# A change to a kernel

A Trainium2 kernel in raw Bass. Each change is traced through the code before it is run; then its result is given, and at the end why.

## The inputs

From the reference program:

~~~python
kernel_name = 'mk_conv_seq_d2_conv_nchw256_r4_ece2c6'
_drawn_inputs = setup_inputs
def setup_inputs(seed: int=0):
    np.random.seed(seed)
    _w = jnp.asarray
    def _rec_inputs():
        import jax
        import jax.numpy as jnp
        _gk = jax.random.key(seed)
        x = -0.000125 + 0.9999 * jax.random.normal(jax.random.fold_in(_gk, 1), (32, 64, 16, 16), jnp.float32)
        return x
    x = _rec_inputs()
    def _L0_conv_setup():
        import jax, jax.numpy as jnp
        from jax import lax
        import numpy as np
        key = jax.random.key(seed)
        k1, k2, k3 = jax.random.split(key, 3)
        B, C, H, W = (32, 64, 16, 16)
        KC, KS = (5, 5)
        x = jax.random.normal(k1, (B, C, H, W), dtype=jnp.float32)
        w_c = jax.random.normal(k2, (1, 1, KC), dtype=jnp.float32) * 0.3
        w_s = jax.random.normal(k3, (1, 2, KS, KS), dtype=jnp.float32) * 0.2
        return {'x': x, 'w_c': w_c, 'w_s': w_s}
    _L0_conv_all = _L0_conv_setup()
    _L0_conv_in = {k: v for k, v in _L0_conv_all.items() if k in ('w_c', 'w_s')}
    del _L0_conv_all
    def _L1_conv_setup():
        import math
        import jax, jax.numpy as jnp
        import numpy as np
        CHANNELS = 64
        NUM_HEADS = 4
        GROUPS = 32
        EPS = 1e-05
        key = jax.random.key(seed)
        ks = jax.random.split(key, 7)
        b, c, h, w = (8, CHANNELS, 48, 48)
        return {'x': jax.random.normal(ks[0], (b, c, h, w), dtype=jnp.float32), 'gn_w': jax.random.uniform(ks[1], (c,), dtype=jnp.float32), 'gn_b': jax.random.normal(ks[2], (c,), dtype=jnp.float32) * 0.02, 'qkv_w': jax.random.normal(ks[3], (3 * c, c), dtype=jnp.float32) * (1.0 / math.sqrt(c)), 'qkv_b': jax.random.normal(ks[4], (3 * c,), dtype=jnp.float32) * 0.02, 'proj_w': jax.random.normal(ks[5], (c, c), dtype=jnp.float32) * (1.0 / math.sqrt(c)), 'proj_b': jax.random.normal(ks[6], (c,), dtype=jnp.float32) * 0.02}
    _L1_conv_all = _L1_conv_setup()
    _L1_conv_in = {k: v for k, v in _L1_conv_all.items() if k in ('gn_w', 'gn_b', 'qkv_w', 'qkv_b', 'proj_w', 'proj_b')}
    del _L1_conv_all
    return {'x': x, 'L0_conv_w_c': _L0_conv_in['w_c'], 'L0_conv_w_s': _L0_conv_in['w_s'], 'L1_conv_gn_w': _L1_conv_in['gn_w'], 'L1_conv_gn_b': _L1_conv_in['gn_b'], 'L1_conv_qkv_w': _L1_conv_in['qkv_w'], 'L1_conv_qkv_b': _L1_conv_in['qkv_b'], 'L1_conv_proj_w': _L1_conv_in['proj_w'], 'L1_conv_proj_b': _L1_conv_in['proj_b']}
def setup_inputs(seed=0):
    import zlib
    import numpy as np
    out = dict(_drawn_inputs(seed))
    spreads = {}
    factors = {'L0_conv_w_c': 6.445,
     'L0_conv_w_s': 15.909,
     'L1_conv_gn_b': 2.963,
     'L1_conv_qkv_b': 3.23,
     'L1_conv_proj_b': 2.797}
    for name, (base, spread) in spreads.items():
        noise = np.random.default_rng([zlib.crc32(name.encode()), seed]).standard_normal(out[name].shape)
        drawn = base * np.exp(spread * noise) if base else spread * noise
        out[name] = jnp.asarray(drawn.astype(out[name].dtype))
    for name, factor in factors.items():
        out[name] = (out[name] * factor).astype(out[name].dtype)
    return out
~~~

## The kernel

This version passes the check below.

~~~python
from contextlib import ExitStack
import concourse.bass as bass
from concourse import mybir
F32 = mybir.dt.float32
BF16 = mybir.dt.bfloat16
ALU = mybir.AluOpType
ACT = mybir.ActivationFunctionType
AX = mybir.AxisListType
P = 128
IMAGES, C, SIDE = 32, 64, 16
N = SIDE * SIDE
PAIRS = IMAGES // 2
HEADS, HD = 4, 16
TILES = N // P
KS = 5
GROUP = 4
GROUPS = PAIRS // GROUP
SLOTS = 6
KQ = SLOTS * HD
UNITS = 2 * HEADS
RING = 3
EPS = 1e-5
GN = 8
SCALE = float(HD) ** -0.5
KPAD = SIDE * (SIDE + KS - 1)
C_IDENT, C_BAND, C_DX, C_GROUP, C_MEAN = 0, 128, 768, 848, 976
C_END = 978
def program(nc, x, w_rows, vecs, w_all, consts, out):
    ctx = ExitStack()
    with ctx:
        def sb(name, shape, dt=F32):
            return ctx.enter_context(nc.sbuf_tensor(name, shape, dt))
        def sem(name):
            return ctx.enter_context(nc.semaphore(name))
        bank = [ctx.enter_context(nc.psum_tensor(f"bank{i}", [P, 512], F32)) for i in range(8)]
        parts_dram = nc.dram_tensor("parts_dram", [RING, 3, 2, HD, HEADS * 2 * N], BF16).ap()
        gate_dram = nc.dram_tensor("gate_dram", [IMAGES, N], F32).ap()
        xall = sb("xall", [P, PAIRS, N])
        ycall = sb("ycall", [P, PAIRS, N])
        gate = sb("gate", [P, PAIRS, N])
        con = sb("con", [P, C_END])
        wall = sb("wall", [P, 448])
        vec = sb("vec", [P, 5])
        wrow = sb("wrow", [P, KS + 2 * KS * KS])
        ident = con[:, C_IDENT:C_IDENT + P]
        groupavg = con[:, C_GROUP:C_GROUP + P]
        identb = sb("identb", [P, P], BF16)
        ysum = sb("ysum", [P, PAIRS])
        ytap = sb("ytap", [P, GROUPS, KS, GROUP])
        yscale = sb("yscale", [P, PAIRS])
        bandprod = sb("bandprod", [P, 2 * KS * SIDE * KS])
        bandrow = sb("bandrow", [P, 2, KS * SIDE])
        toep = sb("toep", [P, 2, TILES, KPAD])
        maps = sb("maps", [P, TILES, 2, IMAGES])
        gate_s = sb("gate_s", [IMAGES, N])
        pbias = sb("pbias", [P, 1])
        bn6 = sb("bn6", [P, 6])
        mv = sb("mv", [P, 2])
        gmv = sb("gmv", [P, 2])
        negvar = sb("negvar", [P, 1])
        vareps = sb("vareps", [P, 1])
        gna = sb("gna", [P, 1])
        gnb = sb("gnb", [P, 1])
        xn = sb("xn", [P, RING, N])
        z32 = sb("z32", [P, 2 * N])
        rest = sb("rest", [P, 2 * N])
        parts = sb("parts", [P, RING, 3, 2 * N], BF16)
        qs = sb("qs", [P, RING, HEADS, 2, N], BF16)
        ks = sb("ks", [P, RING, HEADS, 2, N], BF16)
        negmax = sb("negmax", [P, RING, HEADS, 2, TILES], BF16)
        maxrow = sb("maxrow", [16, RING, P], BF16)
        pt = sb("pt", [P, UNITS, TILES, N])
        vs = sb("vs", [P, RING, TILES, 2, HEADS, 2 * HD])
        rstd = sb("rstd", [P, 1])
        mhalf = sb("mhalf", [P, 1])
        otok = sb("otok", [P, 2 * N // 32, 32])
        orec = sb("orec", [P, 2 * N // 32])
        onorm = sb("onorm", [P, 2 * N])
        yo = sb("yo", [P, RING, N])
        outb = sb("outb", [P, RING, N])
        b_qk, b_v, b_p, w_gn, b_gn = (vec[:, i:i + 1] for i in range(5))
        w_qk = [wall[:, a * P:(a + 1) * P] for a in range(2)]
        w_v = wall[:, 256:384]
        w_p = wall[:, 384:448]
        s_bank = [bank[0], bank[1]]
        st_bank = [bank[2], bank[3]]
        o_bank = bank[4]
        z_bank = bank[5]
        v_psum = bank[6][:, 0:256]
        mt_psum = bank[6][0:16, 320:384].bitcast(BF16)
        y_psum = bank[7][:, 0:256]
        gs_psum = bank[7][:, 0:2]
        rows_in, con_in, wall_in, vec_in = sem("rows_in"), sem("con_in"), sem("wall_in"), sem("vec_in")
        x_in = [sem(f"x_in{g}") for g in range(GROUPS)]
        mhalf_ready = sem("mhalf_ready")
        identb_ready, fixed_ready = sem("identb_ready"), sem("fixed_ready")
        ysum_ready, ytap_ready, yconv_ready, ys_ready = sem("ysum_ready"), sem("ytap_ready"), sem("yconv_ready"), sem("ys_ready")
        yc_ready, yt_ready, cmax_done, avg_ready, maps_ready = sem("yc_ready"), sem("yt_ready"), sem("cmax_done"), sem("avg_ready"), sem("maps_ready")
        prod_ready, band_ready, toep_zero, toep_in = sem("prod_ready"), sem("band_ready"), sem("toep_zero"), sem("toep_in")
        sconv_ready, gate_ready, gate_out = sem("sconv_ready"), sem("gate_ready"), sem("gate_out")
        gate_in = [sem(f"gate_in{g}") for g in range(GROUPS)]
        pb_ready, pbias_ready = sem("pb_ready"), sem("pbias_ready")
        u_ready, x1_ready = sem("u_ready"), sem("x1_ready")
        gn_step = sem("gn_step")
        gs_ready, xn_ready = sem("gs_ready"), sem("xn_ready")
        z_ready, v_ready = sem("z_ready"), sem("v_ready")
        p1_ready, z32_ready = sem("p1_ready"), sem("z32_ready")
        split_step = sem("split_step")
        parts_out, stack_in = sem("parts_out"), [sem(f"stack_in{r}") for r in range(RING)]
        s_ready, max_done = sem("s_ready"), sem("max_done")
        mt_ready, mrow_ready, mrow_in = sem("mt_ready"), sem("mrow_ready"), sem("mrow_in")
        st_ready, exp_done = sem("st_ready"), sem("exp_done")
        vs_ready, pv_done = sem("vs_ready"), sem("pv_done")
        norm_step, y_ready = sem("norm_step"), sem("y_ready")
        rstd_ready = sem("rstd_ready")
        yo_ready, out_ready = sem("yo_ready"), sem("out_ready")
        stored = [sem(f"stored{r}") for r in range(RING)]
        def wait(eng, semaphore, value):
            if not isinstance(value, int) or value > 0:
                eng.wait_ge(semaphore, value)
        def at(t, p):
            return t[:, p, :] if isinstance(p, int) else t[:, bass.ds(p, 1), :].rearrange("p a n -> p (a n)")
        AHEAD = 4
        LOOP_FROM, LOOP_TO = 3, 12
        def pipeline(eng, turn):
            def peeled(turns):
                for k in turns:
                    turn(k, lambda d, k=k: (k + d) % RING, lambda d, k=k: 0 <= k + d < PAIRS,
                         lambda d, k=k: (k + d) // RING + 1)
            peeled(range(-AHEAD, LOOP_FROM))
            with eng.Fori(LOOP_FROM // RING, LOOP_TO // RING, 1) as laps:
                for j in range(RING):
                    turn(laps * RING + j, lambda d, j=j: (j + d) % RING, lambda d: True,
                         lambda d, j=j: laps + ((j + d) // RING + 1))
            peeled(range(LOOP_TO, PAIRS + 1))
        block = ctx.enter_context(nc.Block())
        @block.sync
        def _(sp):
            sp.dma_start(xall[:, 0:GROUP, :], x[0:2 * GROUP].rearrange("(g i) c n -> (i c) g n", i=2)).then_inc(x_in[0], 16)
            sp.dma_start(wrow[:, :], w_rows.partition_broadcast(P)).then_inc(rows_in, 16)
            sp.dma_start(con[:, :], consts).then_inc(con_in, 16)
            for g in range(1, GROUPS):
                sp.dma_start(xall[:, g * GROUP:(g + 1) * GROUP, :],
                             x[2 * g * GROUP:2 * (g + 1) * GROUP].rearrange("(g i) c n -> (i c) g n", i=2)).then_inc(x_in[g], 16)
            sp.wait_ge(toep_zero, 1)
            sp.wait_ge(band_ready, 1)
            for t in range(TILES):
                for y in range(SIDE // TILES):
                    r = slice(SIDE * y, SIDE * (y + 1))
                    col = (SIDE // TILES * t + y) * SIDE
                    sp.dma_start(toep[r, :, t, col:col + KS * SIDE], bandrow[r, :, :]).then_inc(toep_in, 16)
            sp.dma_start(wall[:, :], w_all).then_inc(wall_in, 16)
            sp.dma_start(vec[:, :], vecs).then_inc(vec_in, 16)
            sp.wait_ge(gate_ready, 1)
            sp.dma_start(gate_dram, gate_s[:, :]).then_inc(gate_out, 16)
            sp.wait_ge(gate_out, 16)
            for g in range(GROUPS):
                for a in range(2):
                    src = gate_dram[2 * g * GROUP:2 * (g + 1) * GROUP, :].rearrange("(q i) n -> i q n", i=2)[a]
                    sp.dma_start(gate[C * a:C * (a + 1), g * GROUP:(g + 1) * GROUP, :],
                                 src.unsqueeze(0).broadcast_to([C, GROUP, N])).then_inc(gate_in[g], 16)
            def turn(k, slot, has, lap):
                if has(2):
                    r = slot(2)
                    wait(sp, parts_out, 16 * (k + 3))
                    for first, q_parts, k_parts in ((0, (0, 1, 2), (0, 0, 0)), (3, (0, 1), (1, 1)), (5, (0,), (2,))):
                        m = len(q_parts)
                        rows = slice(first * HD, (first + m) * HD)
                        src_q = parts_dram[r, 0:m, 0, :, :].rearrange("s d n -> d s n")
                        src_k = parts_dram[r, k_parts[0], 1, :, :].unsqueeze(1).broadcast_to([HD, m, HEADS * 2 * N])
                        sp.dma_start(qs[rows, r, :, :, :].rearrange("p h a n -> p (h a n)"), src_q).then_inc(stack_in[r], 16)
                        sp.dma_start(ks[rows, r, :, :, :].rearrange("p h a n -> p (h a n)"), src_k).then_inc(stack_in[r], 16)
                if has(-1):
                    wait(sp, out_ready, k)
                    if isinstance(k, int):
                        dst = out[2 * (k - 1):2 * k].rearrange("i c n -> (i c) n")
                    else:
                        dst = out[bass.ds(2 * (k - 1), 2)].rearrange("i c n -> (i c) n")
                    sp.dma_start(dst, outb[:, slot(-1), :]).then_inc(stored[slot(-1)], 16)
                if has(1):
                    wait(sp, mrow_ready, k + 2)
                    sp.dma_start(qs[KQ:KQ + 1, slot(1), :, :, :].rearrange("p h a (t n) -> p (h a t) n", t=TILES),
                                 maxrow[:, slot(1), :]).then_inc(mrow_in, 16)
                if has(3):
                    r = slot(3)
                    wait(sp, split_step, 3 * (k + 4))
                    sp.dma_start(parts_dram[r].rearrange("s g d (h n) -> (g d h) s n", h=HEADS), parts[:, r, :, :]).then_inc(parts_out, 16)
            pipeline(sp, turn)
            for r in range(RING):
                sp.wait_ge(stored[r], 16 * len(range(r, PAIRS, RING)))
        @block.gpsimd
        def _(pool):
            nc.gpsimd.memset(toep[:, :, :, :], 0.0).then_inc(toep_zero, 1)
            nc.gpsimd.memset(mhalf[:, :], -0.5).then_inc(mhalf_ready, 1)
            pool.wait_ge(mhalf_ready, 1)
            nc.gpsimd.memset(vs[:, :, :, :, :, :].rearrange("p r t a h d -> p (r t a h) d")[:, :, HD:2 * HD], 1.0).then_inc(fixed_ready, 1)
            pool.wait_ge(fixed_ready, 1)
            nc.gpsimd.memset(ks[KQ:KQ + 1, :, :, :, :], 1.0).then_inc(fixed_ready, 1)
            pool.wait_ge(fixed_ready, 2)
            def turn(k, slot, has, lap):
                if has(-1):
                    wait(pool, yo_ready, k)
                    wait(pool, stored[slot(-1)], (lap(-1) - 1) * 16)
                    nc.gpsimd.tensor_tensor(outb[:, slot(-1), :], yo[:, slot(-1), :], at(xall, k - 1), ALU.add).then_inc(out_ready, 1)
                r = slot(3)
                if has(3):
                    wait(pool, p1_ready, k + 4)
                    wait(pool, z32_ready, k + 4)
                    nc.gpsimd.tensor_tensor(rest[:, :], z32[:, :], parts[:, r, 0, :], ALU.subtract).then_inc(split_step, 1)
                    wait(pool, split_step, 3 * (k + 3) + 1)
                if has(4):
                    for g in [(k + 4) // GROUP] if isinstance(k, int) else range(1, GROUPS):
                        pool.wait_ge(gate_in[g], 32)
                    nc.gpsimd.tensor_tensor(at(ycall, k + 4), at(ycall, k + 4), at(gate, k + 4), ALU.mult).then_inc(u_ready, 1)
                if has(3):
                    nc.gpsimd.tensor_scalar(parts[:, r, 1, :], rest[:, :], 1.0, 0.0, ALU.mult, ALU.add).then_inc(split_step, 1)
                if has(4):
                    pool.wait_ge(u_ready, k + 5)
                    nc.gpsimd.tensor_tensor(at(xall, k + 4), at(ycall, k + 4), at(xall, k + 4), ALU.add).then_inc(x1_ready, 1)
                if has(3):
                    wait(pool, split_step, 3 * (k + 3) + 2)
                    nc.gpsimd.tensor_tensor(parts[:, r, 2, :], rest[:, :], parts[:, r, 1, :], ALU.subtract).then_inc(split_step, 1)
                if has(4):
                    wait(pool, gn_step, GN * (k + 4) + 6)
                    nc.gpsimd.tensor_tensor(rstd[:, :], vareps[:, :], mhalf[:, :], ALU.pow).then_inc(rstd_ready, 1)
            pipeline(pool, turn)
        @block.scalar
        def _(act):
            act.wait_ge(con_in, 16)
            nc.scalar.copy(identb[:, :], ident).then_inc(identb_ready, 1)
            for g in range(GROUPS):
                act.wait_ge(yconv_ready, g + 1)
                nc.scalar.activation(yscale[:, g * GROUP:(g + 1) * GROUP], bank[2][:, g * GROUP:(g + 1) * GROUP],
                                     ACT.Copy, scale=1.0 / N).then_inc(ys_ready, 1)
                act.wait_ge(ys_ready, g + 1)
                for p in range(g * GROUP, (g + 1) * GROUP):
                    nc.scalar.activation(ycall[:, p, :], xall[:, p, :], ACT.Sigmoid,
                                         scale=yscale[:, p:p + 1]).then_inc(yc_ready, 1)
            act.wait_ge(sconv_ready, 1)
            nc.scalar.activation(gate_s[:, :], bank[4][0:IMAGES, 0:N], ACT.Sigmoid).then_inc(gate_ready, 1)
            def turn(k, slot, has, lap):
                def exps(u0, u1):
                    for u in range(u0, u1):
                        wait(act, st_ready, UNITS * k + u + 1)
                        if u % HEADS == 0:
                            wait(act, pv_done, 2 * (k - 1) + u // HEADS + 1)
                        nc.scalar.activation(pt[:, u, :, :].rearrange("p t n -> p (t n)"), st_bank[u % 2][:, :], ACT.Exp,
                                             scale=SCALE).then_inc(exp_done, 1)
                if has(0):
                    exps(0, 4)
                if has(3):
                    wait(act, z_ready, k + 4)
                    wait(act, parts_out, 16 * (k + 1))
                    nc.scalar.activation(parts[:, slot(3), 0, :], z_bank[:, :], ACT.Identity, bias=b_qk).then_inc(p1_ready, 1)
                    wait(act, split_step, 3 * (k + 2) + 1)
                    nc.scalar.activation(z32[:, :], z_bank[:, :], ACT.Identity, bias=b_qk).then_inc(z32_ready, 1)
                if has(0):
                    exps(4, 6)
                if has(1):
                    wait(act, v_ready, k + 2)
                    wait(act, pv_done, 2 * (k - 1))
                    nc.scalar.copy(vs[:, slot(1), :, :, :, :].rearrange("p t a h d -> p (t a h) d")[:, :, 0:HD],
                                   v_psum.rearrange("p (g d) -> p g d", d=HD)).then_inc(vs_ready, 1)
                if has(-1):
                    wait(act, y_ready, k)
                    nc.scalar.activation(yo[:, slot(-1), :], y_psum, ACT.Identity, bias=pbias[:, 0:1]).then_inc(yo_ready, 1)
                if has(0):
                    exps(6, 8)
                if has(1):
                    wait(act, mt_ready, k + 2)
                    wait(act, mrow_in, 16 * (k - 1))
                    nc.scalar.copy(maxrow[:, slot(1), :], mt_psum).then_inc(mrow_ready, 1)
            act.wait_ge(pbias_ready, 1)
            pipeline(act, turn)
        @block.vector
        def _(dve):
            def ysums(g):
                dve.wait_ge(x_in[g], 16)
                nc.vector.tensor_reduce(ysum[:, g * GROUP:(g + 1) * GROUP], xall[:, g * GROUP:(g + 1) * GROUP, :],
                                        AX.X, ALU.add).then_inc(ysum_ready, 1)
                dve.wait_ge(ysum_ready, g + 1)
                dve.wait_ge(rows_in, 16)
                taps = wrow[:, 0:KS].unsqueeze(2).broadcast_to([P, KS, GROUP])
                sums = ysum[:, g * GROUP:(g + 1) * GROUP].unsqueeze(1).broadcast_to([P, KS, GROUP])
                nc.vector.tensor_tensor(ytap[:, g, :, :], taps, sums, ALU.mult).then_inc(ytap_ready, 1)
            ysums(0)
            dve.wait_ge(con_in, 16)
            rows = 2 * KS
            dx_mask = con[:, C_DX:C_DX + SIDE * KS].rearrange("p (x d) -> p x d", d=KS).unsqueeze(1).broadcast_to([P, rows, SIDE, KS])
            dx_w = wrow[:, KS:KS + rows * KS].rearrange("p (r d) -> p r d", d=KS).unsqueeze(2).broadcast_to([P, rows, SIDE, KS])
            nc.vector.tensor_tensor(bandprod[:, :].rearrange("p (r x d) -> p r x d", r=rows, d=KS), dx_mask, dx_w,
                                    ALU.mult).then_inc(prod_ready, 1)
            dve.wait_ge(prod_ready, 1)
            nc.vector.tensor_reduce(bandrow[:, :, :].rearrange("p m n -> p (m n)"),
                                    bandprod[:, :].rearrange("p (n d) -> p n d", d=KS), AX.X, ALU.add).then_inc(band_ready, 1)
            for g in range(GROUPS):
                if g + 1 < GROUPS:
                    ysums(g + 1)
                for p in range(g * GROUP, (g + 1) * GROUP):
                    dve.wait_ge(yt_ready, p + 1)
                    nc.vector.tensor_reduce(maps[:, :, 1, 2 * p:2 * p + 2],
                                            bank[p % 2][:, 0:256].rearrange("p (t i c) -> p t i c", t=TILES, c=C),
                                            AX.X, ALU.max).then_inc(cmax_done, 1)
            dve.wait_ge(avg_ready, 1)
            nc.vector.tensor_copy(maps[:, :, 0, :].rearrange("p t (q i) -> p q t i", i=2),
                                  bank[3][:, 0:64].rearrange("p (q t i) -> p q t i", t=TILES, i=2)).then_inc(maps_ready, 1)
            dve.wait_ge(pb_ready, 1)
            dve.wait_ge(vec_in, 16)
            nc.vector.tensor_tensor(pbias[:, :], bank[5][:, 0:1], b_p, ALU.add).then_inc(pbias_ready, 1)
            def turn(k, slot, has, lap):
                p = k + 4
                x1 = at(xall, p) if has(4) else None
                def gn(i):
                    if i == 0:
                        wait(dve, x1_ready, p + 1)
                        op = nc.vector.bn_stats(bn6[:, :], x1)
                    else:
                        if i > 1:
                            wait(dve, gn_step, GN * p + i)
                        if i == 1:
                            op = nc.vector.bn_aggr(mv[:, :], bn6[:, :])
                        elif i == 2:
                            op = nc.vector.scalar_tensor_tensor(mv[:, 1:2], mv[:, 0:1], mv[:, 0:1], mv[:, 1:2], ALU.mult, ALU.add)
                        elif i == 3:
                            wait(dve, gs_ready, p + 1)
                            op = nc.vector.tensor_copy(gmv[:, :], gs_psum)
                        elif i == 4:
                            op = nc.vector.scalar_tensor_tensor(negvar[:, :], gmv[:, 0:1], gmv[:, 0:1], gmv[:, 1:2], ALU.mult, ALU.subtract)
                        else:
                            op = nc.vector.tensor_scalar(vareps[:, :], negvar[:, :], -1.0, EPS, ALU.mult, ALU.add)
                    op.then_inc(gn_step, 1)
                def gn_finish(i):
                    if i == 0:
                        wait(dve, rstd_ready, k + 4)
                        nc.vector.tensor_tensor(gna[:, :], rstd[:, :], w_gn, ALU.mult).then_inc(gn_step, 1)
                    elif i == 1:
                        wait(dve, gn_step, GN * (k + 3) + 7)
                        nc.vector.scalar_tensor_tensor(gnb[:, :], gmv[:, 0:1], gna[:, 0:1], b_gn, ALU.mult, ALU.subtract).then_inc(gn_step, 1)
                    else:
                        wait(dve, gn_step, GN * (k + 4))
                        wait(dve, v_ready, k + 1)
                        wait(dve, z_ready, k + 1)
                        nc.vector.tensor_scalar(xn[:, slot(3), :], at(xall, k + 3), gna[:, 0:1], gnb[:, 0:1], ALU.mult, ALU.subtract).then_inc(xn_ready, 1)
                def norm(i):
                    if i == 0:
                        wait(dve, pv_done, 2 * k)
                        op = nc.vector.transpose(otok[:, :, :].rearrange("p b c -> p (b c)"), o_bank[:, :])
                    else:
                        wait(dve, norm_step, 4 * (k - 1) + i)
                        if i == 1:
                            op = nc.vector.reciprocal(orec[:, :], otok[:, :, HD])
                        elif i == 2:
                            op = nc.vector.tensor_tensor(otok[:, :, 0:HD], otok[:, :, 0:HD],
                                                         orec[:, :].unsqueeze(2).broadcast_to([P, 2 * N // 32, HD]), ALU.mult)
                        else:
                            wait(dve, y_ready, k - 1)
                            op = nc.vector.transpose(onorm[:, :], otok[:, :, :].rearrange("p b c -> p (b c)"))
                    op.then_inc(norm_step, 1)
                def rowmax(u):
                    wait(dve, s_ready, UNITS * (k + 1) + u + 1)
                    if u == 0:
                        wait(dve, mt_ready, k - 1)
                    nc.vector.tensor_reduce(negmax[:, slot(1), u % HEADS, u // HEADS, :],
                                            s_bank[u % 2][:, :].rearrange("p (t n) -> p t n", t=TILES),
                                            AX.X, ALU.max, negate=True).then_inc(max_done, 1)
                for u in range(UNITS):
                    if has(4) and u == 5:
                        wait(dve, gn_step, GN * p + 1)
                    if has(1):
                        rowmax(u)
                    if has(-1) and u < 4:
                        norm(u)
                    if has(3) and u in (1, 2, 3):
                        gn_finish(u - 1)
                    if has(4) and u in (4, 5, 6):
                        gn(u - 4)
                if has(4):
                    for i in range(3, 6):
                        gn(i)
            pipeline(dve, turn)
        @block.tensor
        def _(pe):
            pe.wait_ge(con_in, 16)
            for g in range(GROUPS):
                pe.wait_ge(ytap_ready, g + 1)
                for d in range(KS):
                    mm = pe.matmul(bank[2][:, g * GROUP:(g + 1) * GROUP], con[:, C_BAND + d * P:C_BAND + (d + 1) * P],
                                   ytap[:, g, d, :], start=(d == 0), stop=(d == KS - 1))
                mm.then_inc(yconv_ready, 1)
                for p in range(g * GROUP, (g + 1) * GROUP):
                    pe.wait_ge(yc_ready, p + 1)
                    if p >= 2:
                        pe.wait_ge(cmax_done, p - 1)
                    for t in range(TILES):
                        mm = pe.transpose(bank[p % 2][:, t * P:(t + 1) * P], ycall[:, p, t * P:(t + 1) * P], ident)
                    mm.then_inc(yt_ready, 1)
                    for t in range(TILES):
                        c = 4 * p + 2 * t
                        mm = pe.matmul(bank[3][:, c:c + 2], ycall[:, p, t * P:(t + 1) * P], con[:, C_MEAN:C_MEAN + 2],
                                       start=True, stop=True)
            mm.then_inc(avg_ready, 1)
            pe.wait_ge(wall_in, 16)
            pe.wait_ge(vec_in, 16)
            for a in range(2):
                mm = pe.matmul(bank[5][64 * a:64 * a + 64, 0:1], w_p, b_v, start=True, stop=True)
            mm.then_inc(pb_ready, 1)
            pe.wait_ge(maps_ready, 1)
            pe.wait_ge(cmax_done, PAIRS)
            pe.wait_ge(toep_in, 16 * SIDE)
            for t in range(TILES):
                for m in range(2):
                    mm = pe.matmul(bank[4][0:IMAGES, 0:N], maps[:, t, m, :], toep[:, m, t, 2 * SIDE:2 * SIDE + N],
                                   start=(t == 0 and m == 0), stop=(t == TILES - 1 and m == 1))
            mm.then_inc(sconv_ready, 1)
            pe.wait_ge(identb_ready, 1)
            pe.wait_ge(fixed_ready, 2)
            pe.wait_ge(gate_ready, 1)
            pe.wait_ge(pbias_ready, 1)
            def turn(k, slot, has, lap):
                last = k + 3 if not isinstance(k, int) else min(k + 3, PAIRS - 1)
                gn_copied = GN * last + 4
                def st(u):
                    a, h = u // HEADS, u % HEADS
                    wait(pe, exp_done, UNITS * k + u - 1)
                    if u == 0:
                        wait(pe, mrow_in, 16 * (k + 1))
                    for t in range(TILES):
                        mm = pe.matmul(st_bank[u % 2][:, t * N:(t + 1) * N], ks[0:KQ + 1, slot(0), h, a, t * P:(t + 1) * P],
                                       qs[0:KQ + 1, slot(0), h, a, :], start=True, stop=True)
                    mm.then_inc(st_ready, 1)
                def s(u):
                    a, h = u // HEADS, u % HEADS
                    wait(pe, max_done, UNITS * (k + 1) + u - 1)
                    if u == 0:
                        wait(pe, stack_in[slot(1)], lap(1) * 96)
                    for t in range(TILES):
                        mm = pe.matmul(s_bank[u % 2][:, t * N:(t + 1) * N], qs[0:KQ, slot(1), h, a, t * P:(t + 1) * P],
                                       ks[0:KQ, slot(1), h, a, :], start=True, stop=True)
                    mm.then_inc(s_ready, 1)
                def pv(a):
                    wait(pe, exp_done, UNITS * k + HEADS * (a + 1))
                    if a == 0:
                        wait(pe, norm_step, 4 * (k - 1) + 1)
                        wait(pe, vs_ready, k + 1)
                    for t in range(TILES):
                        for h in range(HEADS):
                            mm = pe.matmul(o_bank[32 * h:32 * h + 32, a * N:(a + 1) * N], vs[:, slot(0), t, a, h, :],
                                           pt[:, HEADS * a + h, t, :], start=(t == 0), stop=(t == TILES - 1))
                    mm.then_inc(pv_done, 1)
                def qk():
                    wait(pe, xn_ready, k + 4)
                    wait(pe, z32_ready, k + 3)
                    for a in range(2):
                        mm = pe.matmul(z_bank[:, a * N:(a + 1) * N], w_qk[a], xn[:, slot(3), :], start=True, stop=True)
                    mm.then_inc(z_ready, 1)
                def v():
                    wait(pe, mrow_ready, k + 1)
                    wait(pe, xn_ready, k + 2)
                    for t in range(TILES):
                        mm = pe.matmul(v_psum[:, t * P:(t + 1) * P], xn[:, slot(1), t * P:(t + 1) * P], w_v, start=True, stop=True)
                    mm.then_inc(v_ready, 1)
                def proj():
                    wait(pe, norm_step, 4 * k)
                    wait(pe, gn_step, gn_copied)
                    for a in range(2):
                        mm = pe.matmul(y_psum[64 * a:64 * a + 64, :], w_p, onorm[:, a * N:(a + 1) * N], start=True, stop=True)
                    mm.then_inc(y_ready, 1)
                def groupstats():
                    wait(pe, gn_step, GN * (k + 4) + 3)
                    wait(pe, yo_ready, k)
                    mm = pe.matmul(gs_psum, groupavg, mv[:, :], start=True, stop=True)
                    mm.then_inc(gs_ready, 1)
                def maxt():
                    wait(pe, max_done, UNITS * (k + 2))
                    wait(pe, vs_ready, k + 2)
                    mm = pe.transpose(mt_psum, negmax[:, slot(1), :, :, :].rearrange("p h a t -> p (h a t)"), identb[:, :])
                    mm.then_inc(mt_ready, 1)
                for u in range(UNITS):
                    if has(0):
                        st(u)
                    if has(1):
                        s(u)
                    if u == 3 and has(3):
                        qk()
                    if u == 2 and has(1):
                        v()
                    if u == 5 and has(-1):
                        proj()
                    if u == 4 and has(0):
                        pv(0)
                if has(1):
                    maxt()
                if has(4):
                    groupstats()
                if has(0):
                    pv(1)
            pipeline(pe, turn)
def constants():
    import numpy as np
    c = np.zeros((P, C_END), np.float32)
    i, j = np.arange(P)[:, None], np.arange(P)[None, :]
    c[:, C_IDENT:C_IDENT + P] = i == j
    for d in range(KS):
        c[:, C_BAND + d * P:C_BAND + (d + 1) * P] = (i // C == j // C) & (i - j + KS // 2 == d)
    xp, d = np.arange(SIDE)[:, None], np.arange(KS)[None, :]
    for r in range(P):
        c[r, C_DX:C_DX + SIDE * KS] = (r % SIDE - xp + KS // 2 == d).reshape(-1)
    c[:, C_GROUP:C_GROUP + P] = 0.5 * (i // 2 == j // 2)
    c[:, C_MEAN:C_MEAN + 2] = (i // C == np.arange(2)[None, :]) / C
    return c
def kernel(x, L0_conv_w_c, L0_conv_w_s, L1_conv_gn_w, L1_conv_gn_b, L1_conv_qkv_w, L1_conv_qkv_b, L1_conv_proj_w, L1_conv_proj_b):
    import numpy as np
    import concourse.bacc as bacc
    from concourse.bass_utils import run_bass_kernel_spmd
    x, w_c, w_s, gn_w, gn_b, qkv_w, qkv_b, proj_w, proj_b = (np.asarray(a) for a in (
        x, L0_conv_w_c, L0_conv_w_s, L1_conv_gn_w, L1_conv_gn_b, L1_conv_qkv_w, L1_conv_qkv_b, L1_conv_proj_w, L1_conv_proj_b))
    w_rows = np.concatenate([w_c.reshape(-1), w_s[0, :, ::-1, :].reshape(-1)])
    qk = qkv_w[:2 * C].reshape(2, HEADS, HD, C).transpose(3, 0, 2, 1).reshape(C, 2 * C)
    w_all = np.zeros((P, 448), np.float32)
    w_all[0:C, 0:128] = qk
    w_all[C:P, 128:256] = qk
    w_all[0:C, 256:320] = qkv_w[2 * C:].T
    w_all[C:P, 320:384] = qkv_w[2 * C:].T
    vecs = np.zeros((P, 5), np.float32)
    vecs[:, 0] = qkv_b[:2 * C].reshape(2, HEADS, HD).transpose(0, 2, 1).reshape(-1)
    for h in range(HEADS):
        w_all[32 * h:32 * h + HD, 384:448] = proj_w[:, h * HD:(h + 1) * HD].T
        vecs[32 * h:32 * h + HD, 1] = qkv_b[2 * C + h * HD:2 * C + (h + 1) * HD]
    for i, v in ((2, proj_b), (3, gn_w), (4, gn_b)):
        vecs[0:C, i] = v
        vecs[C:P, i] = v
    arrays = {"x": x.reshape(IMAGES, C, N), "w_rows": w_rows, "vecs": vecs, "w_all": w_all, "consts": constants()}
    nc = bacc.Bacc("TRN2", target_bir_lowering=False, num_devices=1)
    args = [nc.dram_tensor(n, list(a.shape), F32, kind="ExternalInput").ap() for n, a in arrays.items()]
    out = nc.dram_tensor("out", [IMAGES, C, N], F32, kind="ExternalOutput").ap()
    program(nc, *args, out)
    r = run_bass_kernel_spmd(nc, [{n: np.ascontiguousarray(a) for n, a in arrays.items()}], core_ids=[0])
    return r.results[0]["out"].reshape(IMAGES, C, SIDE, SIDE)
~~~

## The check

Each version is built for the chip and then run in the instruction-level simulator with its race detector on. The run must end, and the outputs must be finite and agree with the reference within bounds. A version can fail by a data race, a semaphore race, a deadlock, NaN or inf, wrong values, a read of memory that it has not written, or a refusal by the build. The simulator fills memory that was never written with NaN and refuses most reads of bytes that still belong to an earlier tile.

## Change 1, to the kernel above

~~~diff
--- before.py
+++ after.py
@@ -73,11 +73,10 @@
         vs = sb("vs", [P, RING, TILES, 2, HEADS, 2 * HD])
         rstd = sb("rstd", [P, 1])
         mhalf = sb("mhalf", [P, 1])
-        otok = sb("otok", [P, 2 * N // 32, 32])
+        o_tok = sb("otok", [P, 2 * N // 32, 32])
         orec = sb("orec", [P, 2 * N // 32])
         onorm = sb("onorm", [P, 2 * N])
         yo = sb("yo", [P, RING, N])
-        outb = sb("outb", [P, RING, N])
         b_qk, b_v, b_p, w_gn, b_gn = (vec[:, i:i + 1] for i in range(5))
         w_qk = [wall[:, a * P:(a + 1) * P] for a in range(2)]
         w_v = wall[:, 256:384]
@@ -114,25 +113,25 @@
         norm_step, y_ready = sem("norm_step"), sem("y_ready")
         rstd_ready = sem("rstd_ready")
         yo_ready, out_ready = sem("yo_ready"), sem("out_ready")
-        stored = [sem(f"stored{r}") for r in range(RING)]
+        stored = sem("stored")
         def wait(eng, semaphore, value):
             if not isinstance(value, int) or value > 0:
                 eng.wait_ge(semaphore, value)
         def at(t, p):
             return t[:, p, :] if isinstance(p, int) else t[:, bass.ds(p, 1), :].rearrange("p a n -> p (a n)")
-        AHEAD = 4
-        LOOP_FROM, LOOP_TO = 3, 12
+        AHEAD, BEHIND = 5, 2
+        LOOP_FROM, LOOP_TO = 2, 11
         def pipeline(eng, turn):
             def peeled(turns):
                 for k in turns:
                     turn(k, lambda d, k=k: (k + d) % RING, lambda d, k=k: 0 <= k + d < PAIRS,
                          lambda d, k=k: (k + d) // RING + 1)
             peeled(range(-AHEAD, LOOP_FROM))
-            with eng.Fori(LOOP_FROM // RING, LOOP_TO // RING, 1) as laps:
-                for j in range(RING):
+            with eng.Fori(0, (LOOP_TO - LOOP_FROM) // RING, 1) as laps:
+                for j in range(LOOP_FROM, LOOP_FROM + RING):
                     turn(laps * RING + j, lambda d, j=j: (j + d) % RING, lambda d: True,
                          lambda d, j=j: laps + ((j + d) // RING + 1))
-            peeled(range(LOOP_TO, PAIRS + 1))
+            peeled(range(LOOP_TO, PAIRS + BEHIND))
         block = ctx.enter_context(nc.Block())
         @block.sync
         def _(sp):
@@ -170,13 +169,13 @@
                         src_k = parts_dram[r, k_parts[0], 1, :, :].unsqueeze(1).broadcast_to([HD, m, HEADS * 2 * N])
                         sp.dma_start(qs[rows, r, :, :, :].rearrange("p h a n -> p (h a n)"), src_q).then_inc(stack_in[r], 16)
                         sp.dma_start(ks[rows, r, :, :, :].rearrange("p h a n -> p (h a n)"), src_k).then_inc(stack_in[r], 16)
-                if has(-1):
-                    wait(sp, out_ready, k)
+                if has(-2):
+                    wait(sp, out_ready, k - 1)
                     if isinstance(k, int):
-                        dst = out[2 * (k - 1):2 * k].rearrange("i c n -> (i c) n")
+                        dst = out[2 * (k - 2):2 * (k - 1)].rearrange("i c n -> (i c) n")
                     else:
-                        dst = out[bass.ds(2 * (k - 1), 2)].rearrange("i c n -> (i c) n")
-                    sp.dma_start(dst, outb[:, slot(-1), :]).then_inc(stored[slot(-1)], 16)
+                        dst = out[bass.ds(2 * (k - 2), 2)].rearrange("i c n -> (i c) n")
+                    sp.dma_start(dst, at(xall, k - 2)).then_inc(stored, 16)
                 if has(1):
                     wait(sp, mrow_ready, k + 2)
                     sp.dma_start(qs[KQ:KQ + 1, slot(1), :, :, :].rearrange("p h a (t n) -> p (h a t) n", t=TILES),
@@ -186,8 +185,7 @@
                     wait(sp, split_step, 3 * (k + 4))
                     sp.dma_start(parts_dram[r].rearrange("s g d (h n) -> (g d h) s n", h=HEADS), parts[:, r, :, :]).then_inc(parts_out, 16)
             pipeline(sp, turn)
-            for r in range(RING):
-                sp.wait_ge(stored[r], 16 * len(range(r, PAIRS, RING)))
+            sp.wait_ge(stored, 16 * PAIRS)
         @block.gpsimd
         def _(pool):
             nc.gpsimd.memset(toep[:, :, :, :], 0.0).then_inc(toep_zero, 1)
@@ -198,31 +196,29 @@
             nc.gpsimd.memset(ks[KQ:KQ + 1, :, :, :, :], 1.0).then_inc(fixed_ready, 1)
             pool.wait_ge(fixed_ready, 2)
             def turn(k, slot, has, lap):
-                if has(-1):
-                    wait(pool, yo_ready, k)
-                    wait(pool, stored[slot(-1)], (lap(-1) - 1) * 16)
-                    nc.gpsimd.tensor_tensor(outb[:, slot(-1), :], yo[:, slot(-1), :], at(xall, k - 1), ALU.add).then_inc(out_ready, 1)
+                if has(5):
+                    for g in [(k + 5) // GROUP] if isinstance(k, int) else range(1, GROUPS):
+                        pool.wait_ge(gate_in[g], 32)
+                    nc.gpsimd.tensor_tensor(at(ycall, k + 5), at(ycall, k + 5), at(gate, k + 5), ALU.mult).then_inc(u_ready, 1)
+                    pool.wait_ge(u_ready, k + 6)
+                    nc.gpsimd.tensor_tensor(at(xall, k + 5), at(ycall, k + 5), at(xall, k + 5), ALU.add).then_inc(x1_ready, 1)
+                if has(4):
+                    wait(pool, gn_step, GN * (k + 4) + 6)
+                    nc.gpsimd.tensor_tensor(rstd[:, :], vareps[:, :], mhalf[:, :], ALU.pow).then_inc(rstd_ready, 1)
                 r = slot(3)
                 if has(3):
                     wait(pool, p1_ready, k + 4)
                     wait(pool, z32_ready, k + 4)
+                    wait(pool, split_step, 3 * (k + 3))
                     nc.gpsimd.tensor_tensor(rest[:, :], z32[:, :], parts[:, r, 0, :], ALU.subtract).then_inc(split_step, 1)
                     wait(pool, split_step, 3 * (k + 3) + 1)
-                if has(4):
-                    for g in [(k + 4) // GROUP] if isinstance(k, int) else range(1, GROUPS):
-                        pool.wait_ge(gate_in[g], 32)
-                    nc.gpsimd.tensor_tensor(at(ycall, k + 4), at(ycall, k + 4), at(gate, k + 4), ALU.mult).then_inc(u_ready, 1)
+                if has(-2):
+                    wait(pool, yo_ready, k - 1)
+                    nc.gpsimd.tensor_tensor(at(xall, k - 2), yo[:, slot(-2), :], at(xall, k - 2), ALU.add).then_inc(out_ready, 1)
                 if has(3):
                     nc.gpsimd.tensor_scalar(parts[:, r, 1, :], rest[:, :], 1.0, 0.0, ALU.mult, ALU.add).then_inc(split_step, 1)
-                if has(4):
-                    pool.wait_ge(u_ready, k + 5)
-                    nc.gpsimd.tensor_tensor(at(xall, k + 4), at(ycall, k + 4), at(xall, k + 4), ALU.add).then_inc(x1_ready, 1)
-                if has(3):
                     wait(pool, split_step, 3 * (k + 3) + 2)
                     nc.gpsimd.tensor_tensor(parts[:, r, 2, :], rest[:, :], parts[:, r, 1, :], ALU.subtract).then_inc(split_step, 1)
-                if has(4):
-                    wait(pool, gn_step, GN * (k + 4) + 6)
-                    nc.gpsimd.tensor_tensor(rstd[:, :], vareps[:, :], mhalf[:, :], ALU.pow).then_inc(rstd_ready, 1)
             pipeline(pool, turn)
         @block.scalar
         def _(act):
@@ -247,7 +243,7 @@
                         nc.scalar.activation(pt[:, u, :, :].rearrange("p t n -> p (t n)"), st_bank[u % 2][:, :], ACT.Exp,
                                              scale=SCALE).then_inc(exp_done, 1)
                 if has(0):
-                    exps(0, 4)
+                    exps(0, 2)
                 if has(3):
                     wait(act, z_ready, k + 4)
                     wait(act, parts_out, 16 * (k + 1))
@@ -255,21 +251,24 @@
                     wait(act, split_step, 3 * (k + 2) + 1)
                     nc.scalar.activation(z32[:, :], z_bank[:, :], ACT.Identity, bias=b_qk).then_inc(z32_ready, 1)
                 if has(0):
-                    exps(4, 6)
+                    exps(2, 5)
                 if has(1):
                     wait(act, v_ready, k + 2)
-                    wait(act, pv_done, 2 * (k - 1))
                     nc.scalar.copy(vs[:, slot(1), :, :, :, :].rearrange("p t a h d -> p (t a h) d")[:, :, 0:HD],
                                    v_psum.rearrange("p (g d) -> p g d", d=HD)).then_inc(vs_ready, 1)
-                if has(-1):
-                    wait(act, y_ready, k)
-                    nc.scalar.activation(yo[:, slot(-1), :], y_psum, ACT.Identity, bias=pbias[:, 0:1]).then_inc(yo_ready, 1)
                 if has(0):
-                    exps(6, 8)
+                    exps(5, 8)
                 if has(1):
                     wait(act, mt_ready, k + 2)
                     wait(act, mrow_in, 16 * (k - 1))
                     nc.scalar.copy(maxrow[:, slot(1), :], mt_psum).then_inc(mrow_ready, 1)
+                if has(4):
+                    wait(act, gn_step, GN * (k + 5))
+                    wait(act, v_ready, k + 2)
+                    nc.scalar.activation(xn[:, slot(4), :], at(xall, k + 4), ACT.Identity, bias=gnb[:, 0:1], scale=gna[:, 0:1]).then_inc(xn_ready, 1)
+                if has(-1):
+                    wait(act, y_ready, k)
+                    nc.scalar.activation(yo[:, slot(-1), :], y_psum, ACT.Identity, bias=pbias[:, 0:1]).then_inc(yo_ready, 1)
             act.wait_ge(pbias_ready, 1)
             pipeline(act, turn)
         @block.vector
@@ -308,8 +307,8 @@
             dve.wait_ge(vec_in, 16)
             nc.vector.tensor_tensor(pbias[:, :], bank[5][:, 0:1], b_p, ALU.add).then_inc(pbias_ready, 1)
             def turn(k, slot, has, lap):
-                p = k + 4
-                x1 = at(xall, p) if has(4) else None
+                p = k + 5
+                x1 = at(xall, p) if has(5) else None
                 def gn(i):
                     if i == 0:
                         wait(dve, x1_ready, p + 1)
@@ -323,38 +322,35 @@
                             op = nc.vector.scalar_tensor_tensor(mv[:, 1:2], mv[:, 0:1], mv[:, 0:1], mv[:, 1:2], ALU.mult, ALU.add)
                         elif i == 3:
                             wait(dve, gs_ready, p + 1)
-                            op = nc.vector.tensor_copy(gmv[:, :], gs_psum)
+                            wait(dve, gn_step, GN * p)
+                            op = nc.vector.tensor_scalar(gmv[:, :], gs_psum, -1.0, None, ALU.mult)
                         elif i == 4:
-                            op = nc.vector.scalar_tensor_tensor(negvar[:, :], gmv[:, 0:1], gmv[:, 0:1], gmv[:, 1:2], ALU.mult, ALU.subtract)
+                            op = nc.vector.scalar_tensor_tensor(negvar[:, :], gmv[:, 0:1], gmv[:, 0:1], gmv[:, 1:2], ALU.mult, ALU.add)
                         else:
                             op = nc.vector.tensor_scalar(vareps[:, :], negvar[:, :], -1.0, EPS, ALU.mult, ALU.add)
                     op.then_inc(gn_step, 1)
                 def gn_finish(i):
                     if i == 0:
-                        wait(dve, rstd_ready, k + 4)
+                        wait(dve, rstd_ready, k + 5)
+                        wait(dve, xn_ready, k + 4)
                         nc.vector.tensor_tensor(gna[:, :], rstd[:, :], w_gn, ALU.mult).then_inc(gn_step, 1)
-                    elif i == 1:
-                        wait(dve, gn_step, GN * (k + 3) + 7)
-                        nc.vector.scalar_tensor_tensor(gnb[:, :], gmv[:, 0:1], gna[:, 0:1], b_gn, ALU.mult, ALU.subtract).then_inc(gn_step, 1)
                     else:
-                        wait(dve, gn_step, GN * (k + 4))
-                        wait(dve, v_ready, k + 1)
-                        wait(dve, z_ready, k + 1)
-                        nc.vector.tensor_scalar(xn[:, slot(3), :], at(xall, k + 3), gna[:, 0:1], gnb[:, 0:1], ALU.mult, ALU.subtract).then_inc(xn_ready, 1)
+                        wait(dve, gn_step, GN * (k + 4) + 7)
+                        nc.vector.scalar_tensor_tensor(gnb[:, :], gmv[:, 0:1], gna[:, 0:1], b_gn, ALU.mult, ALU.add).then_inc(gn_step, 1)
                 def norm(i):
                     if i == 0:
                         wait(dve, pv_done, 2 * k)
-                        op = nc.vector.transpose(otok[:, :, :].rearrange("p b c -> p (b c)"), o_bank[:, :])
+                        op = nc.vector.transpose(o_tok[:, :, :].rearrange("p b c -> p (b c)"), o_bank[:, :])
                     else:
                         wait(dve, norm_step, 4 * (k - 1) + i)
                         if i == 1:
-                            op = nc.vector.reciprocal(orec[:, :], otok[:, :, HD])
+                            op = nc.vector.reciprocal(orec[:, :], o_tok[:, :, HD])
                         elif i == 2:
-                            op = nc.vector.tensor_tensor(otok[:, :, 0:HD], otok[:, :, 0:HD],
+                            op = nc.vector.tensor_tensor(o_tok[:, :, 0:HD], o_tok[:, :, 0:HD],
                                                          orec[:, :].unsqueeze(2).broadcast_to([P, 2 * N // 32, HD]), ALU.mult)
                         else:
                             wait(dve, y_ready, k - 1)
-                            op = nc.vector.transpose(onorm[:, :], otok[:, :, :].rearrange("p b c -> p (b c)"))
+                            op = nc.vector.transpose(onorm[:, :], o_tok[:, :, :].rearrange("p b c -> p (b c)"))
                     op.then_inc(norm_step, 1)
                 def rowmax(u):
                     wait(dve, s_ready, UNITS * (k + 1) + u + 1)
@@ -364,17 +360,27 @@
                                             s_bank[u % 2][:, :].rearrange("p (t n) -> p t n", t=TILES),
                                             AX.X, ALU.max, negate=True).then_inc(max_done, 1)
                 for u in range(UNITS):
-                    if has(4) and u == 5:
-                        wait(dve, gn_step, GN * p + 1)
                     if has(1):
                         rowmax(u)
-                    if has(-1) and u < 4:
-                        norm(u)
-                    if has(3) and u in (1, 2, 3):
-                        gn_finish(u - 1)
-                    if has(4) and u in (4, 5, 6):
-                        gn(u - 4)
+                    if has(-1) and u == 3:
+                        norm(0)
                 if has(4):
+                    gn_finish(0)
+                if has(-1):
+                    norm(1)
+                if has(4):
+                    gn_finish(1)
+                if has(5):
+                    gn(0)
+                    wait(dve, gn_step, GN * p + 1)
+                if has(-1):
+                    norm(2)
+                if has(5):
+                    gn(1)
+                    gn(2)
+                if has(-1):
+                    norm(3)
+                if has(5):
                     for i in range(3, 6):
                         gn(i)
             pipeline(dve, turn)
@@ -417,8 +423,6 @@
             pe.wait_ge(gate_ready, 1)
             pe.wait_ge(pbias_ready, 1)
             def turn(k, slot, has, lap):
-                last = k + 3 if not isinstance(k, int) else min(k + 3, PAIRS - 1)
-                gn_copied = GN * last + 4
                 def st(u):
                     a, h = u // HEADS, u % HEADS
                     wait(pe, exp_done, UNITS * k + u - 1)
@@ -437,14 +441,14 @@
                         mm = pe.matmul(s_bank[u % 2][:, t * N:(t + 1) * N], qs[0:KQ, slot(1), h, a, t * P:(t + 1) * P],
                                        ks[0:KQ, slot(1), h, a, :], start=True, stop=True)
                     mm.then_inc(s_ready, 1)
-                def pv(a):
-                    wait(pe, exp_done, UNITS * k + HEADS * (a + 1))
+                def pv(d, a):
+                    wait(pe, exp_done, UNITS * (k + d) + HEADS * (a + 1))
                     if a == 0:
-                        wait(pe, norm_step, 4 * (k - 1) + 1)
-                        wait(pe, vs_ready, k + 1)
+                        wait(pe, norm_step, 4 * (k + d - 1) + 1)
+                        wait(pe, vs_ready, k + d + 1)
                     for t in range(TILES):
                         for h in range(HEADS):
-                            mm = pe.matmul(o_bank[32 * h:32 * h + 32, a * N:(a + 1) * N], vs[:, slot(0), t, a, h, :],
+                            mm = pe.matmul(o_bank[32 * h:32 * h + 32, a * N:(a + 1) * N], vs[:, slot(d), t, a, h, :],
                                            pt[:, HEADS * a + h, t, :], start=(t == 0), stop=(t == TILES - 1))
                     mm.then_inc(pv_done, 1)
                 def qk():
@@ -461,13 +465,16 @@
                     mm.then_inc(v_ready, 1)
                 def proj():
                     wait(pe, norm_step, 4 * k)
-                    wait(pe, gn_step, gn_copied)
+                    if has(5):
+                        wait(pe, gn_step, GN * (k + 5) + 4)
+                    else:
+                        wait(pe, yo_ready, k - 1)
                     for a in range(2):
                         mm = pe.matmul(y_psum[64 * a:64 * a + 64, :], w_p, onorm[:, a * N:(a + 1) * N], start=True, stop=True)
                     mm.then_inc(y_ready, 1)
                 def groupstats():
-                    wait(pe, gn_step, GN * (k + 4) + 3)
-                    wait(pe, yo_ready, k)
+                    wait(pe, gn_step, GN * (k + 5) + 3)
+                    wait(pe, yo_ready, k - 1)
                     mm = pe.matmul(gs_psum, groupavg, mv[:, :], start=True, stop=True)
                     mm.then_inc(gs_ready, 1)
                 def maxt():
@@ -475,25 +482,28 @@
                     wait(pe, vs_ready, k + 2)
                     mm = pe.transpose(mt_psum, negmax[:, slot(1), :, :, :].rearrange("p h a t -> p (h a t)"), identb[:, :])
                     mm.then_inc(mt_ready, 1)
+                if has(1):
+                    s(0)
+                    s(1)
                 for u in range(UNITS):
                     if has(0):
                         st(u)
-                    if has(1):
-                        s(u)
-                    if u == 3 and has(3):
+                    if has(-1) and u == 0:
+                        pv(-1, 1)
+                    if has(3) and u == 1:
                         qk()
-                    if u == 2 and has(1):
+                    if has(1) and u == 2:
                         v()
-                    if u == 5 and has(-1):
-                        proj()
-                    if u == 4 and has(0):
-                        pv(0)
+                    if has(0) and u == 6:
+                        pv(0, 0)
+                    if has(1) and u + 2 < UNITS:
+                        s(u + 2)
                 if has(1):
                     maxt()
-                if has(4):
+                if has(5):
                     groupstats()
-                if has(0):
-                    pv(1)
+                if has(-1):
+                    proj()
             pipeline(pe, turn)
 def constants():
     import numpy as np
~~~

### Trace

1. The diff, in order.
- `otok` becomes `o_tok` (same bytes). `outb` is dropped.
- `stored` becomes one semaphore. `AHEAD, BEHIND = 5, 2`; the loop covers 2..10.
- sync: stores `at(xall, k - 2)` after `out_ready`, with one final wait.
- gpsimd: gating moves to pair k+5, pow stays at k+4, a `split_step` wait is added, and the residual is added in place into `xall` for k-2.
- scalar: exps regrouped 2/3/3; the `pv_done` wait before `vs` is removed; `xn` for k+4 is now an activation; `yo` moves last.
- vector: gn for k+5, gna/gnb for k+4, `gmv` negated, norm steps moved.
- tensor: `s` runs two units ahead, `pv(-1, 1)` is in the next turn, `pv(0, 0)` is at u=6, and `groupstats` and `proj` end the turn.

2. Loop arithmetic. Laps 0..2 with j = 2,3,4 give k = 2..10. `slot` is (j+d)%3, equal to (k+d)%3. At k=2, k-2=0; at k=10, k+5=15; so `has` returning True is right. `lap(d)` is laps+(j+d)//3+1 = (k+d)//3+1. Peeled turns are -5..1 and 11..17. Turn 17 handles only pair 15 in `has(-2)`. Closed.

3. `gn_step`. Turn k starts at 8(k+4)+6. gna makes it +7, and gnb waits for `GN * (k + 4) + 7` and makes 8(k+5). gn(0) makes GN*p+1 with p=k+5, and that is waited for before gn(1). gn(2) waits +2, gn(3) +3, gn(4) +4, gn(5) +5, ending at +6. Turn -5 runs only gn for pair 0: 0 to 6, and turn -4 continues to 8. The counts match.

4. Does the negation keep the maths? `gmv` = (-mean, -E[x²]). `negvar` = mean² - E[x²], as before. `gnb` = -mean*gna + b, and the activation computes gna*x + gnb. The old form was x*gna - (mean*gna - b). Equal. The scalar engine takes [P,1] pointers for scale and bias, as the Trainium skill's ScalarE page states. The vector multiply reads one PSUM tensor and writes fp32 SBUF, which is legal.

5. Single-buffered statistics. Can gna be rewritten while the scalar engine reads it? `wait(dve, xn_ready, k + 4)` covers xn of pair k+3. gnb follows it. `gmv` is rewritten only after `wait(dve, gn_step, GN * p)`, so gnb's read is over. `vareps` of k+5 follows `rstd_ready >= k+5`, i.e. pow of k+4 has finished. `rstd` is rewritten after `GN*(k+4)+6`, past gna of k+3. `mv` is rewritten after gn(3) saw `gs_ready` for the previous pair. All closed.

6. `xn` ring. Pair k+4 takes the slot of k+1. Its `v_ready >= k+2` means v of pair k+1 is over, and qk of k+1 ran in turn k-2. The TensorE page says matmuls complete in program order. Turn -1: pair 3 takes slot 0 after `v_ready >= 1`. Its `xall` input is ordered by `gn_step`, itself behind `x1_ready`. Closed.

7. Removed `pv_done` wait. `vs` for k+1 replaces k-2. The last reader of k-2 is `pv(-1, 1)` in PE turn k-1, u=0. The scalar engine waits for `v_ready >= k+2`, issued in PE turn k at u=2, later in the same ordered stream. That still covers it.

8. `pt` and `o_bank`. exps u=0 waits for `pv_done >= 2k-1`, pv a=0 of k-1 in the previous turn; u=4 waits for 2k, given at u=0 of PE turn k. norm(0) waits for 2k; `pv(0, 0)` waits for `norm_step >= 4(k-1)+1`, so bank 4 is not written while read. `o_tok` reuse: `pv_done` 2k follows `proj` of turn k-1, which waited for `norm_step` 4(k-1), i.e. norm(3) of k-2 is finished.

9. Bank 7. `groupstats` waits for `yo_ready >= k-1`, so y of k-2 has been read. `proj` then waits for `GN*(k+5)+4`, the gs read. At k=11 there is no groupstats; `yo_ready >= 10` guards it and the last gs read (pair 15) was waited for in turn 10. At k=16 it waits for 15, met by scalar turn 15.

10. `yo` ring, the thin place. The write of pair m-1 in scalar turn m replaces m-4, read by pool in turn m-2.
- Up to m=11, `gn_step` leads back through `rstd_ready` to pool turn m, past that read.
- m=12: `split_step >= 3*14+1` is pool turn 11, past turn 10.
- m=13: s of pair 14 needs `stack_in`, which needs split 45, issued after the add of pair 9. m=14 is the same with pair 15 and split 48.
- m=15: pool turn 13 adds pair 11 with no split after it. Is anything behind it? sync turn 13 waits for `out_ready >= 12` before the maxrow DMA of pair 14; PE turn 14 waits for `mrow_in >= 240`, and exps of turn 14 follow.
- m=16: `out_ready >= 13`, then the pair 15 DMA, then `mrow_in >= 256` in PE turn 15. Ordered.

11. In-place `xall`. The pool add of k-2 waits for `yo_ready >= k-1`. The scalar queue is FIFO, so xn of k-2 is finished, and bn_stats before it. The store waits for `out_ready >= k-1`, and nobody writes that pair again. The pool's own earlier write is behind this chain.

12. Shared DMA counts. The DMA page warns that two DMAs sharing a semaphore can meet an intermediate wait. `stored` has only the total wait, 16*16=256. `parts_out` still issues one at a time: the DMA of pair j follows the `16*j` wait. `mrow_in` for k+1 needs `mt_ready` of turn k, after PE passed `16*(k+1)`. Closed.

13. Splits and stacks. `rest` is rewritten after `split_step >= 3(k+3)`, the new wait. `z32` and `parts` keep their waits. The stack DMA of pair k+2 replaces k-1; sync passed `mrow_ready >= k+1` in turn k-1, and that maxt follows st(7) of k-1. `s_bank`: s(0) waits for 8(k+1)-1, the rowmax of s(6). Fine even though s is earlier.

14. Deadlock in a middle turn. Pool turn k: gating, then pow (vector turn k-1), then rest. Rest needs qk at PE u=1, which needs xn of k+3 from scalar turn k-1. Of this turn, scalar exps 0,1 need st(0), st(1) only. st(4) waits for 8k+3, after z32, which needs pool turn k-1. norm(0) after rowmax(3) needs pv at u=0. `groupstats` needs gn(2), behind norm(2), while norm(3) needs y of turn k-1. `proj` needs norm(3) and gn(3), both after `gs_ready`. Scalar xn precedes the wait for `y_ready`. sync's `out_ready >= k-1` needs yo of turn k-1. No cycle; `maxt` needs only vs and rowmax of this turn. Turns -5..-1 fill likewise.

15. Operands. The store now reads SBUF at a register offset inside the loop, and the scalar engine reads `xall` so too. The Trainium skill does not forbid either; pool and vector already use this form. SBUF shrinks. Every use of `otok` in norm is renamed.

16. Weighing: no access is left open. The riskiest is the reuse of `yo` in turns 15 and 16, closed by `wait(sp, out_ready, k - 1)` standing before the maxrow DMA. The rest of the doubt is the register-offset SBUF source of the store. The forecast is a pass.

Verdict before the run: it passes the check (chance of passing: 86 in 100).

### Result

The version passed the check.

## Why change 1 passed

A near version failed with a data race:

~~~text
PsumBankConflict: PSUM bank conflict (core 0): PE WRITE(bank7) and the earlier DVE READ(bank7) both use PSUM bank 7, partitions 0-31, and nothing orders them: the earlier instruction is DVE instruction #108 and engine PE is only synchronized with DVE instructions through #107.
Prior Instruction I-1301 : DVE TensorScalarPtr wait:S[gn_step]>=48 out=[dt.float32@gmv_set:[[2, 128], [1, 2]]] in=[dt.float32@bank7_set:[[512, 128], [1, 2]], -1] op0=AluOpType.mult reverse0=False op1=AluOpType.bypass reverse1=False apply_transpose=False is_tensor_scalar_addr=False is_scalar_tensor_tensor=False is_tensor_tensor_scan=False negate_second_output=False  update:S[gn_step]++1
[cut]
~~~

From that version to this one:

~~~diff
--- before.py
+++ after.py
@@ -210,4 +210,5 @@
                     wait(pool, p1_ready, k + 4)
                     wait(pool, z32_ready, k + 4)
+                    wait(pool, split_step, 3 * (k + 3))
                     nc.gpsimd.tensor_tensor(rest[:, :], z32[:, :], parts[:, r, 0, :], ALU.subtract).then_inc(split_step, 1)
                     wait(pool, split_step, 3 * (k + 3) + 1)
@@ -465,6 +466,8 @@
                 def proj():
                     wait(pe, norm_step, 4 * k)
-                    if has(4):
-                        wait(pe, gn_step, GN * (k + 4) + 4)
+                    if has(5):
+                        wait(pe, gn_step, GN * (k + 5) + 4)
+                    else:
+                        wait(pe, yo_ready, k - 1)
                     for a in range(2):
                         mm = pe.matmul(y_psum[64 * a:64 * a + 64, :], w_p, onorm[:, a * N:(a + 1) * N], start=True, stop=True)
~~~

Bank 7 holds two things: `gs_psum = bank[7][:, 0:2]` and `y_psum = bank[7][:, 0:256]`. PE now issues `groupstats()` for pair k+5 and then `proj()` in the same turn. DVE's `gn(3)` must read `gs_psum` between them. `gn(3)` of pair p raises `gn_step` to 8p+4, so `wait(pe, gn_step, GN * (k + 5) + 4)` holds `proj` until that read is complete.

The near version waited for `GN * (k + 4) + 4`, one pair too early. Its message names the read: a DVE op writing `gmv` from `bank7`, with `wait:S[gn_step]>=48`. That is `wait(dve, gn_step, GN * p)` with p=6, so k=1, the first turn in which `proj` runs. The near wait asked for 44; the read raises `gn_step` to 52. PE was ordered only through #107, likely `norm(3)`, which `wait(pe, norm_step, 4 * k)` covers and which stands just before `gn(3)`. The PE write is likely `proj`.

The deciding rule is that a PE write and a DVE read of one PSUM bank and quadrant need an order. It comes from the message, and the Trainium skill's PSUM page says the same.

From k=11 no `groupstats` runs, so the `else` branch, `wait(pe, yo_ready, k - 1)`, keeps `proj` behind the scalar read of the previous `y_psum`. What happens without it there is not run.

The trace in hindsight. The forecast was right. Step 9 decided it: it found the `GN*(k+5)+4` wait, the absence of `groupstats` at k=11 and the `yo_ready >= 10` guard. Step 16 ranked the `yo` ring as riskiest; the near run failed in bank 7, which the trace had closed.

Step 14 is false in "`proj` needs norm(3) and gn(3), both after `gs_ready`". Only `gn(3)` waits for `gs_ready`; `norm(3)` is issued before it and waits for `norm_step` and `y_ready`. The absence of a cycle still follows.

The pass settles, for the build and the simulator, step 15's doubt about a store whose SBUF source has a register offset. It settles nothing about the chip.

To carry over. When one PSUM bank carries two results and a software pipeline shifts one producer by a pair, recompute the semaphore value of the last read before the next write, and check the tail turns where that producer no longer runs.
